# A change to a kernel

A Trainium2 kernel in raw Bass. Each change is traced through the code before it is run; then its result is given, and at the end why.

## The inputs

The reference program's inputs, by name, type and shape:

~~~text
x: float32 [32, 32, 256]
ctx_1024: float32 [32, 257, 256]
mask_BxSxS_ik0: int32 [32, 32, 32]
mask_BxS2_if0: int32 [32, 257]
L0_xattn_Wq1: float32 [256, 512]
L0_xattn_Wk1: float32 [256, 512]
L0_xattn_Wv1: float32 [256, 512]
L0_xattn_Wk2: float32 [256, 512]
L0_xattn_Wv2: float32 [256, 512]
L0_xattn_Wo: float32 [512, 256]
L0_xattn_bo: float32 [256]
L0_attn_Wq: float32 [256, 256]
L0_attn_bq: float32 [256]
L0_attn_Wk: float32 [256, 256]
L0_attn_bk: float32 [256]
L0_attn_Wv: float32 [256, 256]
L0_attn_bv: float32 [256]
L0_attn_Wg: float32 [256, 256]
L0_attn_bg: float32 [256]
L0_attn_gamma: float32 [16]
L0_ffn_gate_w: float32 [8, 256]
L0_ffn_gate_b: float32 [8]
L0_ffn_w1: float32 [8, 256, 1024]
L0_ffn_b1: float32 [8, 1024]
L0_ffn_w2: float32 [8, 1024, 256]
L0_ffn_b2: float32 [8, 256]
L0_ffn_sw1: float32 [256, 1024]
L0_ffn_sb1: float32 [1024]
L0_ffn_sw2: float32 [1024, 256]
L0_ffn_sb2: float32 [256]
L1_xattn_sa_w: float32 [6, 4, 256, 256]
L1_xattn_sa_b: float32 [6, 4, 256]
L1_xattn_ca_w: float32 [6, 4, 256, 256]
L1_xattn_ca_b: float32 [6, 4, 256]
L1_xattn_ln_g: float32 [6, 3, 256]
L1_xattn_ln_b: float32 [6, 3, 256]
L1_xattn_w1: float32 [6, 256, 1024]
L1_xattn_b1: float32 [6, 1024]
L1_xattn_w2: float32 [6, 1024, 256]
L1_xattn_b2: float32 [6, 256]
L1_attn_Wqkv: float32 [256, 768]
L1_attn_Wo: float32 [256, 256]
L1_attn_bo: float32 [256]
L1_ffn_g1: float32 [256]
L1_ffn_be1: float32 [256]
L1_ffn_mix_w: float32 [256, 256]
L1_ffn_mix_b: float32 [256]
L1_ffn_g2: float32 [256]
L1_ffn_be2: float32 [256]
L1_ffn_router_w: float32 [256, 8]
L1_ffn_w1: float32 [8, 256, 1024]
L1_ffn_b1: float32 [8, 1024]
L1_ffn_w2: float32 [8, 1024, 256]
L1_ffn_b2: float32 [8, 256]
L2_xattn_Wk: float32 [256, 256]
L2_xattn_bk: float32 [256]
L2_xattn_Wv: float32 [256, 256]
L2_xattn_bv: float32 [256]
L2_xattn_Wq: float32 [256, 256]
L2_xattn_bq: float32 [256]
L2_xattn_Woff: float32 [80, 256]
L2_xattn_boff: float32 [80]
L2_xattn_Wo: float32 [256, 256]
L2_xattn_bo: float32 [256]
L2_attn_proj_mat: float32 [16, 128]
L2_attn_Wq: float32 [256, 256]
L2_attn_bq: float32 [256]
L2_attn_Wk: float32 [256, 256]
L2_attn_bk: float32 [256]
L2_attn_Wv: float32 [256, 256]
L2_attn_bv: float32 [256]
L2_attn_Wo: float32 [256, 256]
L2_attn_bo: float32 [256]
L2_ffn_w_gate: int32 [768, 256]
L2_ffn_w_up: int32 [768, 256]
L2_ffn_w_down: int32 [256, 768]
L3_xattn_Wq: float32 [256, 256]
L3_xattn_bq: float32 [256]
L3_xattn_Wkv: float32 [512, 256]
L3_xattn_bkv: float32 [512]
L3_xattn_q_gamma: float32 [16]
L3_xattn_q_beta: float32 [16]
L3_xattn_k_gamma: float32 [16]
L3_xattn_k_beta: float32 [16]
L3_xattn_Wproj: float32 [256, 256]
L3_xattn_bproj: float32 [256]
L3_attn_a_logit: float32 [256]
L3_attn_W_dx: float32 [272, 256]
L3_attn_b_dx: float32 [256]
L3_attn_W_x: float32 [272, 256]
L3_attn_b_x: float32 [256]
L3_attn_W_gx: float32 [256, 256]
L3_attn_b_gx: float32 [256]
L3_attn_W_ga: float32 [256, 256]
L3_attn_b_ga: float32 [256]
L3_attn_W_o: float32 [256, 256]
L3_attn_b_o: float32 [256]
L3_ffn_Wq: float32 [256, 256]
L3_ffn_bq: float32 [256]
L3_ffn_Wk: float32 [256, 256]
L3_ffn_bk: float32 [256]
L3_ffn_Wv: float32 [256, 256]
L3_ffn_bv: float32 [256]
L3_ffn_Wp: float32 [256, 256]
L3_ffn_bp: float32 [256]
L3_ffn_Wr: float32 [15, 256]
L3_ffn_br: float32 [15]
L3_ffn_Ws: float32 [2, 256]
L3_ffn_bs: float32 [2]
L3_ffn_temperature: float32 [16, 1, 1]
L3_ffn_query_embedding: float32 [16, 1, 16]
~~~

## The kernel

This version passes the check below. Parts that the changes do not touch are left out, as marked.

~~~python
from contextlib import ExitStack
import numpy as np
import concourse.bass as bass
from concourse import mybir
F32 = mybir.dt.float32
I32 = mybir.dt.int32
ALU = mybir.AluOpType
ACT = mybir.ActivationFunctionType
AX = mybir.AxisListType
P = 128
NB = 32
LQ = 32
# ... lines 13 to 1610 left out
def fourier_attention(E, w, rows, bq, bk, proj):
    nc, ps = E.nc, E.ps
    wq, wk, wv, wo = w
    NCHK = 4
    ROUND = 2
    CH = ROUND * NCHK
    MAGIC = 12582912.0
    TURN = 6.283185
    with ExitStack() as st:
# ... lines 1620 to 1629 left out
        with nc.Fori(0, NG // ROUND) as pair:
            g0 = pair * ROUND
            with nc.Block(no_gpsimd_drain=True) as block:
                @block.tensor
                def _(pe):
# ... lines 1635 to 1653 left out
                    def project(hc):
                        if hc >= 2:
                            pe.wait_ge(s["turns_ready"], hc - 1)
                        for i in range(2):
                            for a in range(4):
                                h = 4 * (hc % NCHK) + a
                                last = mm(ps[:, 2 * (hc % 2) + i, a * P:(a + 1) * P], proj[:, h % 8], qk[:, hc // NCHK, 2 * i + h // 8], start=True, stop=True)
# ... lines 1661 to 1670 left out
                    def values(hc):
                        pe.wait_ge(s["masked"], hc + 1)
                        gi = hc // NCHK
                        if hc == 0:
                            pe.wait_ge(s["v_ready"], ROUND)
                        if hc == NCHK:
                            pe.wait_ge(s["o_ready"], 1)
                        for a in range(4):
                            h = 4 * (hc % NCHK) + a
# ... lines 1680 to 1689 left out
                        pe.wait_ge(s["oT_ready"], gi + 1)
                        for c in range(DC):
                            last = mm(ps[:, 7, D:2 * D], oT[:, c], wo[:, c], start=c == 0, stop=c == DC - 1)
                        last.then_inc(s["y_ready"], 1)
                    project(0)
                    project(1)
                    for k in range(CH + 1):
                        if k < CH:
                            scores(k)
                        if k:
                            values(k - 1)
                        if k + 2 < CH:
                            project(k + 2)
                        if k == NCHK + 2:
                            transpose_o(0)
                        if k == NCHK + 3:
                            output(0)
                    transpose_o(1)
                    output(1)
                @block.vector
                def _(dve):
                    v = nc.vector
                    link = chain(dve, s["dve_step"])
                    xg = [E.x[:, bass.ds(g0 + gi, 1)].rearrange("p a d -> p (a d)") for gi in range(ROUND)]
                    for gi in range(ROUND):
                        layer_norm(dve, link, v, s, gi, n_sb[:, gi], xg[gi], stats[:, gi]).then_inc(s["n_ready"], 1)
                    for gi in range(ROUND):
                        dve.wait_ge(s["v_psum"], gi + 1)
                        v.tensor_tensor(v_sb[:, gi], ps[:, 7, 0:D], rows["bv"], ALU.add).then_inc(s["v_ready"], 1)
                    def reduce_angles(hc):
                        u, f = turns[:, hc % 2], frac[:, hc % 2]
                        dve.wait_ge(s["turns_ready"], hc + 1)
                        link(v.tensor_scalar(rnd[:], u, MAGIC, -MAGIC, ALU.add, ALU.add))
                        if hc >= 2:
                            dve.wait_ge(s["cos_ready"], hc - 1)
                        v.tensor_tensor(f, u, rnd[:], ALU.subtract).then_inc(s["frac_ready"], 1)
                        dve.wait_ge(s["frac_ready"], hc + 1)
                        v.scalar_tensor_tensor(u, f, -1.0, f, ALU.mult, ALU.max).then_inc(s["abs_ready"], 1)
                    def mask(hc):
                        dve.wait_ge(s["scores_done"], hc + 1)
                        if hc >= 2:
                            dve.wait_ge(s["o_done"], hc - 1)
                        v.scalar_tensor_tensor(sc[:, hc % 2], ps[:, 4 + hc % 2].rearrange("p (a q) -> p a q", a=4), 1.0 / 128,
                                               E.c("same_seq").unsqueeze(1).to_broadcast([P, 4, P]), ALU.mult, ALU.mult).then_inc(s["masked"], 1)
                    def output(gi):
                        dve.wait_ge(s["y_ready"], gi + 1)
                        link(v.tensor_tensor(ytmp[:], ps[:, 7, D:2 * D], rows["bo"], ALU.add))
                        v.tensor_tensor(xg[gi], xg[gi], ytmp[:], ALU.add).then_inc(s["x_done"], 1)
                        dve.wait_ge(s["x_done"], gi + 1)
                    reduce_angles(0)
                    for k in range(CH):
                        if k + 1 < CH:
                            reduce_angles(k + 1)
                        mask(k)
                    output(0)
                    output(1)
                @block.gpsimd
                def _(pool):
                    for gi in range(ROUND):
                        power(E, pool, s, gi, stats[:, gi, 8:9], stats[:, gi, 7:8], 1e-5)
                @block.scalar
                def _(act):
                    a = nc.scalar.activation
                    for gi in range(ROUND):
                        act.wait_ge(s["nT_psum"], gi + 1)
                        nc.scalar.copy(nT[:].rearrange("p c t -> p (c t)"), ps[:, 7, 0:D]).then_inc(s["nT_ready"], 1)
                        act.wait_ge(s["qk_psum"], gi + 1)
                        for i in range(4):
                            b = (bq, bk)[i // 2]
                            last = a(qk[:, gi, i], ps[:, 6, i * P:(i + 1) * P], ACT.Identity, bias=b[:, i % 2:i % 2 + 1])
                        last.then_inc(s["qk_ready"], 1)
                    def to_turns(hc):
                        act.wait_ge(s["p_done"], hc + 1)
                        if hc >= 2:
                            act.wait_ge(s["cos_ready"], hc - 1)
                        nc.scalar.mul(turns[:, hc % 2], ps[:, 2 * (hc % 2):2 * (hc % 2) + 2].rearrange("p a b -> p (a b)"), float(0.25 / (2 * np.pi))).then_inc(s["turns_ready"], 1)
                    def take_o(gi):
                        act.wait_ge(s["o_done"], (gi + 1) * NCHK)
                        nc.scalar.copy(o_sb[:], ps[:, 6, gi * D:(gi + 1) * D]).then_inc(s["o_ready"], 1)
                    def take_oT(gi):
# ... lines 1770 to 1786 stand in the diff
                    take_oT(1)
            end_round(nc, handles)
def gated_mlp(E, w_ints, up, down):
    nc = E.nc
    HC = HID // P
    with ExitStack() as st:
        s, handles = signals(st, nc, "glu", MLP_SIGNALS)
        t, pre = signals(st, nc, "deq", "scaled")
        nT = st.enter_context(nc.sbuf_tensor("glu_nT", [P, DC, NG * P], F32))
        hid = st.enter_context(nc.sbuf_tensor("glu_hid", [P, 2, HC, NG * P // 2], F32))
        sil = st.enter_context(nc.sbuf_tensor("glu_sil", [P, 2, NG * P // 2], F32))
        with nc.Block(no_gpsimd_drain=True) as block:
            @block.vector
            def _(dve):
                for i, (dst, src) in enumerate(w_ints):
                    nc.vector.tensor_scalar(dst, src, float(np.float32(1.0 / 127.0)), None, ALU.mult).then_inc(t["scaled"], 1)
                dve.wait_ge(t["scaled"], len(w_ints))
        end_round(nc, pre)
        feature_major(E, "glut", nT)
        steps = [{"up": up, "down": down, "half": half, "into": E.x, "weight": lambda g: 1.0} for half in range(2)]
        mlp_block(E, s, (hid, sil), nT, steps, HC, None, glu=True)
        end_round(nc, handles)
def gated_recurrence(E, w, rows):
    nc, ps = E.nc, E.ps
    w_dx, w_x, w_gx, w_ga, w_o, pe_dx, pe_x = w
    HALF = NG * P // 2
    col = E.col
    with ExitStack() as st:
        def sb(name, shape):
            return st.enter_context(nc.sbuf_tensor(f"rec_{name}", [P] + shape, F32))
        nT = sb("nT", [DC, NG * P])
        feature_major(E, "rect", nT)
        s, handles = signals(st, nc, "rec", "expit rest_ready root_ready xh_psum xh_ready gates_psum gates_ready scan_done y_ready x_done dve_step var_ready added_eps power_ready")
        expit, keep = sb("expit", [DC]), sb("keep", [DC])
        xh, gx, ga = sb("xh", [DC, HALF]), sb("gx", [DC, HALF]), sb("ga", [DC, HALF])
        co, hh, ytmp = sb("co", [DC, HALF]), sb("hh", [2, DC, HALF]), sb("ytmp", [2, D])
        with nc.Block(no_gpsimd_drain=True) as block:
            @block.tensor
            def _(pe):
                mm = nc.tensor.matmul
                for half in range(2):
                    if half:
                        pe.wait_ge(s["xh_ready"], half)
                    for m in range(DC):
                        for c in range(DC):
                            mm(ps[:, m], w_x[:, c, m * P:(m + 1) * P], nT[:, c, half * HALF:(half + 1) * HALF], start=c == 0, stop=False)
                        last = mm(ps[:, m], pe_x[:, m * P:(m + 1) * P], E.c("pe")[0:16].unsqueeze(1).to_broadcast([16, HALF // P, P]), start=False, stop=True)
                    last.then_inc(s["xh_psum"], 1)
                    pe.wait_ge(s["xh_ready"], half + 1)
                    if half:
                        pe.wait_ge(s["gates_ready"], half)
                    for i, wg in enumerate((w_gx, w_ga)):
                        for m in range(DC):
                            for c in range(DC):
                                last = mm(ps[:, 2 + 2 * i + m], wg[:, c, m * P:(m + 1) * P], xh[:, c], start=c == 0, stop=c == DC - 1)
                    last.then_inc(s["gates_psum"], 1)
                for half in range(2):
                    pe.wait_ge(s["scan_done"], half + 1)
                    for t in range(HALF // P):
                        n = half * (HALF // P) + t
                        if n >= 2:
                            pe.wait_ge(s["x_done"], n - 1)
                        g = n
                        o = ps[:, 6 + n % 2, 0:D]
                        for c in range(DC):
                            mm(o, nT[:, c, g * P:(g + 1) * P], w_dx[:, c], start=c == 0, stop=False)
                        mm(o, E.c("pe")[0:16], pe_dx, start=False, stop=False)
                        for c in range(DC):
                            last = mm(o, hh[:, half, c, t * P:(t + 1) * P], w_o[:, c], start=False, stop=c == DC - 1)
                        last.then_inc(s["y_ready"], 1)
            @block.gpsimd
            def _(pool):
                power(E, pool, s, 0, keep[:], keep[:], 0.0, "half")
            @block.scalar
            def _(act):
                a = nc.scalar.activation
                a(expit[:], col("L3_attn_a_logit"), ACT.Sigmoid).then_inc(s["expit"], 1)
                for half in range(2):
                    act.wait_ge(s["gates_psum"], half + 1)
                    if half:
# ... lines 1867 to 1953 left out
        def cut(w, at, names, out=D):
# ... lines 1955 to 2119 left out
~~~

## The check

Each version is built for the chip and then run in the instruction-level simulator with its race detector on. The run must end, and the outputs must be finite and agree with the reference within bounds. A version can fail by a data race, a semaphore race, a deadlock, NaN or inf, wrong values, a read of memory that it has not written, or a refusal by the build. The simulator fills memory that was never written with NaN and refuses most reads of bytes that still belong to an earlier tile.

## Change 1, to the kernel above

~~~diff
--- before.py
+++ after.py
@@ -1770,17 +1770,18 @@
                         act.wait_ge(s["oT_psum"], gi + 1)
                         nc.scalar.copy(oT[:].rearrange("p c t -> p (c t)"), ps[:, 7, 0:D]).then_inc(s["oT_ready"], 1)
                     to_turns(0)
+                    to_turns(1)
                     for k in range(CH):
-                        if k + 1 < CH:
-                            to_turns(k + 1)
                         act.wait_ge(s["frac_ready"], k + 1)
                         if k >= 2:
                             act.wait_ge(s["scores_done"], k - 1)
                         a(sin[:, k % 2], frac[:, k % 2], ACT.Sin, scale=TURN).then_inc(s["sin_ready"], 1)
                         act.wait_ge(s["abs_ready"], k + 1)
                         a(cos[:, k % 2], turns[:, k % 2], ACT.Sin, scale=-TURN, bias=half_pi[:]).then_inc(s["cos_ready"], 1)
-                        if k == NCHK + 1:
+                        if k == NCHK:
                             take_o(0)
+                        if k + 2 < CH:
+                            to_turns(k + 2)
                         if k == NCHK + 2:
                             take_oT(0)
                     take_o(1)
~~~

### Trace

1. The diff has one hunk, in the scalar program.
   - `to_turns(1)` is added before the loop. It touches `turns[:, 1]`, banks 2 and 3, `p_done`, `turns_ready`.
   - The conditional `to_turns(k + 1)` at the head of each trip is removed.
   - `take_o(0)` moves from k == 5 to k == 4 (NCHK is 4). It touches bank 6, `o_sb`, `o_done`, `o_ready`.
   - `to_turns(k + 2)` for k + 2 < 8 is added after the `take_o` test.

2. The ScalarE queue, before the change: T0; trip 0 T1 S0 C0; trip 1 T2 S1 C1; and so on to trip 5 T6 S5 C5 takeO(0); trip 6 T7 S6 C6 takeOT(0); trip 7 S7 C7. After: T0 T1; trip 0 S0 C0 T2; trip 1 S1 C1 T3; trip 4 S4 C4 takeO(0) T6; trip 5 S5 C5 T7; trip 6 S6 C6 takeOT(0); trip 7 S7 C7. Flattened, T(k+2) after C(k) stands exactly where T(k+2) at the head of trip k+1 stood. Each of T0 to T7 appears once, so `turns_ready` still ends at 8. The one real displacement is takeO(0), from after C5 to between C4 and T6.

3. Does the early `to_turns(1)` lack its input? It waits `p_done` >= 2, and the tensor program issues `project(0)` and `project(1)` before its loop; `project` waits on turns only for `hc >= 2`. The full increment line of `p_done` is left out, but the call's place relative to T0 and S0 is unchanged.

4. Is `turns` overwritten while still in use? T2 writes slot 0 after `act.wait_ge(s["cos_ready"], hc - 1)`, that is >= 1, so C0 has completed. C0 itself waited for `abs_ready` >= 1, which follows the VectorE reads of the slot. T4 waits `cos_ready` >= 3, T7 waits >= 6, meeting C2 and C5. These waits travel with the function, so nothing was lost with the removed lines.

5. Can takeO(0) block forever at trip 4? It waits `o_done` >= 4, meaning `values(3)`; `mask` using `o_done >= hc - 1` agrees with one increment per chunk. The tensor program at k = 4 runs `scores(4)`, then `values(3)`, then `project(6)`.
   - `scores(4)` consumes sin and cos of chunk 4, and S4 and C4 precede takeO(0) on the queue.
   - `values(3)` waits `masked` >= 4, so `mask(3)`. VectorE at k = 3 runs `reduce_angles(4)` first, needing `turns_ready` >= 5: T4 was issued at the end of trip 2. It also needs `cos_ready` >= 3, from C2. Then `mask(3)` needs `scores_done` >= 4 and `o_done` >= 2, both from earlier tensor work.
   - T6, now behind takeO(0), is required first by `reduce_angles(6)` at VectorE trip 5 and by `project(8)`, which does not exist. Neither precedes `values(3)`.
   The chain has no edge back to takeO(0).

6. Does the rest move on? T6 waits `p_done` >= 7: `project(6)` comes after `values(3)` and waits `turns_ready` >= 5, given by T4. At tensor k = 5, `values(4)` waits `o_ready` >= 1, which takeO(0) has already posted. `project(7)` waits `turns_ready` >= 6, given by T5, so T7 at ScalarE trip 5 is served. At k = 6, takeOT(0) waits for `transpose_o(0)`, behind `values(5)`. `mask(5)` follows `reduce_angles(6)`, served by T6. `output(0)` is later still, at tensor k = 7.

7. Could reading bank 6 earlier meet a tensor write? The Trainium skill, "PSUM — Partial Sum Buffer", says that two engines on one bank and quadrant at once collide even at disjoint columns. takeO(0) reads `ps[:, 6, 0:D]` after `o_done` >= 4, so group 0's last values have completed. The second group's first matmul sits behind `if hc == NCHK: pe.wait_ge(s["o_ready"], 1)`, posted by that copy. `values(5)` onward follows on the same queue. VectorE reads the score tiles at banks 4 and 5, and `project(6)` writes banks 0 and 1. Bank 6 is therefore quiet.

8. Is `o_sb` in use when copied? Group 0 is its first write in this block, and `transpose_o(0)` reads it later; takeO(1) stays after the loop. `o_done` >= 4 cannot be met by a fifth values call early, because `values(4)` needs `o_ready`. The bodies of `transpose_o` and `scores` are left out, but their positions are unchanged.

9. Forecast: the reshuffle of `to_turns` is order-preserving, and only the earlier `take_o(0)` is new. Its bank 6 read is the riskiest access; `pe.wait_ge(s["o_ready"], 1)` closes the write side and `o_done` >= 4 the read side. No wait cycle or unordered access was found, so a pass is expected.

Verdict before the run: it passes the check (chance of passing: 96 in 100).

### Result

The version passed the check.

## Why change 1 passed

A near version deadlocked:

~~~text
DeadlockException: Deadlock detected!
simulate(): machine quiescent with 41 timeline(s) still parked — deadlock:
  core 0 I-12107: parked on SemWait { wait: SyncWait { sync_type: semaphore, id: 107, ant_name: Some("four_o_ready"), wait_mode: sem_ge_imm, wait_value: Some(1), wait_reg: None }, receive_overhead_ns: 29 }
  core 0 I-12266: parked on SemWait { wait: SyncWait { sync_type: semaphore, id: 237, ant_name: Some("four_turns_ready"), wait_mode: sem_ge_imm, wait_value: Some(8), wait_reg: None }, receive_overhead_ns: 7 }
[cut]
~~~

From that version to this one:

~~~diff
--- before.py
+++ after.py
@@ -1779,8 +1779,8 @@
                         act.wait_ge(s["abs_ready"], k + 1)
                         a(cos[:, k % 2], turns[:, k % 2], ACT.Sin, scale=-TURN, bias=half_pi[:]).then_inc(s["cos_ready"], 1)
+                        if k == NCHK:
+                            take_o(0)
                         if k + 2 < CH:
                             to_turns(k + 2)
-                        if k == NCHK + 1:
-                            take_o(0)
                         if k == NCHK + 2:
                             take_oT(0)
~~~

The easiest place to break was the queue position of `take_o(0)` against `to_turns(7)`. On the tensor queue, trip 5 runs `scores(5)`, `values(4)`, `project(7)`. `values(4)` waits `o_ready` >= 1, which `take_o(0)` posts. `to_turns(7)` waits `p_done` >= 8, which only comes with `project(7)`. ScalarE must therefore issue `take_o(0)` before `to_turns(7)`. Here `if k == NCHK:` puts it after cos 4 and ahead of `to_turns(6)`. Its own wait, `o_done` >= 4, needs only `values(3)`, which needs neither.

In the near version, trip 5 issued `to_turns(7)` and then `take_o(0)`. ScalarE held at `p_done` >= 8, the tensor engine at `o_ready` >= 1 ahead of `project(7)`. The message prints `four_o_ready` with wait value 1, and `four_turns_ready` with 8, which matches `reduce_angles(7)` on VectorE; the `p_done` wait is likely in the cut part. The kernel before the change escaped because `to_turns(7)` stood at the head of trip 6, after `take_o(0)` at the end of trip 5. The rule comes from the code: a queue held at a wait cannot reach the later instruction that would release it.

The trace in hindsight. The forecast was right. Steps 5 and 6 decided it. Step 5 shows that `take_o(0)` needs nothing queued behind it, and step 6 that `values(4)` finds `o_ready` posted before `project(7)` and `to_turns(7)`. Steps 3, 5, 7 and 8 lean on left-out lines: the increments of `p_done` and `o_done`, the bodies of `scores` and `transpose_o`, and the end of `values`, including the matmul that writes bank 6. The pass settles those doubts for the simulator; a chip run is not run. The trace never stated that `take_o(0)` must precede `to_turns(7)`, though its chain implies it.

To carry over. When software-pipelined calls are moved on one in-order queue, check for each moved wait which later call on that same queue would release it, walking the other engine's queue between the two at the group boundary.
